# A change to a kernel

A Trainium2 kernel in Tile for eight cores. Each change is traced through the code before it is run; then its result is given, and at the end why.

## The inputs

From the reference program:

~~~python
kernel_name = 'mk_adj_preln_d1_adj_r2_35d757'
~~~

The reference program's inputs, by name, type and shape, before any split over the cores:

~~~text
x: bfloat16 [64, 128, 512]
adj: bfloat16 [64, 128, 128]
L0_gnn_n2e_q_w: bfloat16 [512, 512]
L0_gnn_n2e_q_b: bfloat16 [512]
L0_gnn_n2e_k_w: bfloat16 [512, 512]
L0_gnn_n2e_k_b: bfloat16 [512]
L0_gnn_n2e_v_w: bfloat16 [512, 512]
L0_gnn_n2e_v_b: bfloat16 [512]
L0_gnn_e2n_q_w: bfloat16 [512, 512]
L0_gnn_e2n_q_b: bfloat16 [512]
L0_gnn_e2n_k_w: bfloat16 [512, 512]
L0_gnn_e2n_k_b: bfloat16 [512]
L0_gnn_e2n_v_w: bfloat16 [512, 512]
L0_gnn_e2n_v_b: bfloat16 [512]
L0_gnn_norm1_g: bfloat16 [512]
L0_gnn_norm1_b: bfloat16 [512]
L0_gnn_norm2_g: bfloat16 [512]
L0_gnn_norm2_b: bfloat16 [512]
L0_gnn_norm3_g: bfloat16 [512]
L0_gnn_norm3_b: bfloat16 [512]
L0_gnn_ffn_w1: bfloat16 [2048, 512]
L0_gnn_ffn_b1: bfloat16 [2048]
L0_gnn_ffn_w2: bfloat16 [512, 2048]
L0_gnn_ffn_b2: bfloat16 [512]
~~~

## The kernel

This version passes the check below.

~~~python
from contextlib import ExitStack
from concourse import bass, mybir
from concourse.masks import make_identity
BF = mybir.dt.bfloat16
F32 = mybir.dt.float32
ALU = mybir.AluOpType
ACTF = mybir.ActivationFunctionType
AX = mybir.AxisListType
NB = 8
GB = 2
NG = NB // GB
GT = GB * 128
D = 512
H = 8
NEG = 1.0e30
EPS = 1e-5
P = "L0_gnn_"
W6 = ["n2e_q_w", "n2e_k_w", "n2e_v_w", "e2n_q_w", "e2n_k_w", "e2n_v_w"]
def input_shard_spec():
    ab = ("core_a", "core_b")
    spec = {
        "x": (("core_a", "core_b", "hbm"), None, None),
        "adj": (("core_a", "core_b", "hbm"), None, None),
    }
    for w in W6[3:] + ["ffn_w1", "ffn_w2"]:
        spec[P + w] = (ab, "hbm")
    return spec
def kernel(tc, ins, outs):
    nc = tc.nc
    out = outs[0]
    x, adj = ins["x"], ins["adj"]
    groups = [list(range(8))]
    def after(inst, dep):
        tc.add_manual_dep(inst.ins, dep.ins.name,
                          mybir.DependencyInfo(mybir.DependencyClass.NoSync, mybir.DependencyReason.SCHED_ONLY),
                          reason="order")
    with ExitStack() as es:
        const = es.enter_context(tc.tile_pool(name="const", bufs=1))
        gp = es.enter_context(tc.tile_pool(name="grp", bufs=2))
        wk = es.enter_context(tc.tile_pool(name="wk", bufs=3))
        st = es.enter_context(tc.tile_pool(name="st", bufs=6))
        ps = es.enter_context(tc.tile_pool(name="ps", bufs=2, space=bass.MemoryType.PSUM))
        xall = const.tile([128, NB, D], BF, name="xall")
        adjs = wk.tile([128, NB, 128], BF, name="adjs", tag="pr")
        raw01 = gp.tile([128, 2, 4, D], BF, name="raw01", tag="gT", bufs=2)
        raw2 = gp.tile([128, 2, 4, D], BF, name="raw2", tag="gT", bufs=2)
        raw = [raw01[:, 0], raw01[:, 1], raw2[:, 0]]
        def ld_raw(eng, j):
            eng.dma_start(out=raw[j], in_=ins[P + W6[j]][:, :].rearrange("(o p) i -> p o i", p=128))
        def ld_x(eng, a, b):
            eng.dma_start(out=xall[:, a:b, :], in_=x[a:b].rearrange("b t d -> t b d"))
        vrow = const.tile([48, 128], BF, name="vrow")
        vecs = ["n2e_q_b", "n2e_k_b", "e2n_q_b", "e2n_k_b", "norm1_g", "norm1_b", "norm2_g", "norm2_b"]
        def ld_vec(eng, j):
            eng.dma_start(out=vrow[4 * j:4 * j + 4, :], in_=ins[P + vecs[j]][:].rearrange("(o p) -> o p", p=128))
        bc = {}
        def ld_bc(eng, v):
            t = const.tile([128, D], BF, name="bc_" + v)
            eng.dma_start(out=t[:], in_=ins[P + v][:].rearrange("(o d) -> o d", o=1).to_broadcast([128, D]))
            bc[v] = t
        stg3 = const.tile([128, 3, 256], BF, name="stg3")
        ident = const.tile([128, 128], BF, name="ident")
        make_identity(nc, ident[:])
        sy = nc.sync
        ld_x(sy, 0, 1)
        ld_raw(sy, 0)
        ld_x(sy, 1, 2)
        ld_raw(sy, 1)
        for j in range(4):
            ld_vec(sy, j)
        ld_raw(sy, 2)
        ld_bc(sy, "n2e_v_b")
        sy.dma_start(out=adjs[:, 0:2], in_=adj[0:2, :, :].rearrange("b n e -> n b e"))
        for j in range(3):
            sy.dma_start(out=stg3[:, j, :], in_=ins[P + W6[3 + j]][:, :])
        ld_x(sy, 2, 4)
        for j in range(4, 8):
            ld_vec(sy, j)
        sy.dma_start(out=vrow[32:48, :], in_=ins[P + "ffn_b1"][:].rearrange("(o p) -> o p", p=128))
        stg1 = wk.tile([128, 4, 256], BF, name="stg1", tag="pr")
        sy.dma_start(out=stg1[:], in_=ins[P + "ffn_w1"][:, :].rearrange("(b p) i -> p b i", p=128))
        stg2 = wk.tile([128, 1024], BF, name="stg2", tag="pr")
        sy.dma_start(out=stg2[:], in_=ins[P + "ffn_w2"][:, :])
        sy.dma_start(out=adjs[:, 2:8], in_=adj[2:8, :, :].rearrange("b n e -> n b e"))
        ld_x(sy, 4, 8)
        for v in ["e2n_v_b", "norm2_g", "norm2_b", "ffn_b2", "norm3_g", "norm3_b"]:
            ld_bc(sy, v)
        mhalf = const.tile([128, 1], F32, name="mhalf")
        nc.vector.memset(mhalf[:], -0.5)
        act0 = const.tile([128, 1], F32, name="act0")
        nc.scalar.activation(act0[:], mhalf[:], ACTF.Exp)
        warm = ps.tile([128, 4, 128], F32, name="warm", tag="av", bufs=1)
        for _ in range(8):
            nc.tensor.matmul(warm[:], ident[:], ident[:].rearrange("p (o n) -> p o n", o=1).to_broadcast([128, 4, 128]),
                             start=True, stop=True)
        def tp8(dst, blocks, eng, tag="tp"):
            t = ps.tile([128, 8, 128], BF, name="tp", tag=tag, bufs=3 if tag == "S" else 2)
            for i, b in enumerate(blocks):
                nc.tensor.transpose(t[:, i, :], b, ident[:])
            if eng is nc.scalar:
                return eng.copy(dst, t[:, 0:len(blocks), :])
            return eng.tensor_copy(dst, t[:, 0:len(blocks), :])
        def stats(src, k):
            s6 = st.tile([128, 6], F32, name="s6", tag="s6" + k)
            nc.vector.bn_stats(s6[:], src)
            mv = st.tile([128, 2], F32, name="mv", tag="mv" + k)
            nc.vector.bn_aggr(mv[:], s6[:])
            ve = st.tile([128, 1], F32, name="ve", tag="ve" + k)
            nc.vector.tensor_scalar(ve[:], mv[:, 1:2], EPS, None, ALU.add)
            rs = st.tile([128, 1], F32, name="rs", tag="rs" + k)
            nc.gpsimd.tensor_tensor(rs[:], ve[:], mhalf[:], ALU.pow)
            return mv, rs
        def transpose512(src, dst, scale=None, bias=None):
            t = ps.tile([128, 4, 128], BF, name="tp", tag="tp", bufs=2)
            for kc in range(4):
                nc.tensor.transpose(t[:, kc, :], src[:, kc * 128:(kc + 1) * 128], ident[:])
            if scale is None:
                nc.scalar.copy(dst, t[:])
            else:
                for kc in range(4):
                    nc.vector.tensor_scalar(dst[:, kc, :], t[:, kc, :], scale[:, kc:kc + 1], bias[:, kc:kc + 1],
                                            ALU.mult, ALU.add)
        G = [dict() for _ in range(NG)]
        def ln0(g):
            e = G[g]
            e["h"] = gp.tile([128, GB, D], BF, name="h", tag="h", bufs=4)
            e["hT"] = gp.tile([128, 4, GT], BF, name="hT", tag="hT", bufs=3)
            for b in range(GB):
                bg = g * GB + b
                mv, rs = stats(xall[:, bg, :], "0")
                nmr = st.tile([128, 1], F32, name="nmr")
                nc.vector.tensor_scalar(nmr[:], mv[:, 0:1], rs[:], -1.0, ALU.mult, ALU.mult)
                nc.scalar.activation(e["h"][:, b, :], xall[:, bg, :], ACTF.Relu, bias=nmr[:], scale=rs[:])
                transpose512(e["h"][:, b, :], e["hT"][:, :, b * 128:(b + 1) * 128])
        wqkv = [const.tile([128, 4, 4, 128], BF, name=f"wqkv{j}") for j in range(3)]
        wT = const.tile([128, 8, 768], BF, name="wT")
        w1T = const.tile([128, 8, 1024], BF, name="w1T")
        w2T = const.tile([128, 8, 1024], BF, name="w2T")
        def local_w(j):
            for kp in range(2):
                tp8(wqkv[j][:, 2 * kp:2 * kp + 2].rearrange("p k o d -> p (k o) d"),
                    [raw[j][:, oc, kc * 128:(kc + 1) * 128] for kc in (2 * kp, 2 * kp + 1) for oc in range(4)],
                    nc.vector if kp else nc.scalar, "S")
        ln0(0)
        local_w(0)
        vcol = const.tile([128, 48], F32, name="vcol")
        def ld_vcol(a, b):
            vt = ps.tile([128, 48], BF, name="vt", tag="tp", bufs=2)
            nc.tensor.transpose(vt[:, 0:b - a], vrow[a:b, :], ident[a:b, a:b])
            nc.vector.tensor_copy(vcol[:, a:b], vt[:, 0:b - a])
        qbs = const.tile([128, 2, 4], F32, name="qbs")
        kb = [vcol[:, 4:8], vcol[:, 12:16]]
        lng = [vcol[:, 16:20], vcol[:, 24:28]]
        lnb = [vcol[:, 20:24], vcol[:, 28:32]]
        fb1 = vcol[:, 32:48]
        local_w(1)
        ld_vcol(0, 48)
        nc.vector.tensor_scalar(qbs[:, 0, :], vcol[:, 0:4], 0.125, None, ALU.mult)
        nc.vector.tensor_scalar(qbs[:, 1, :], vcol[:, 8:12], 0.125, None, ALU.mult)
        mb = const.tile([128, NB, 128], BF, name="mb")
        nc.vector.tensor_scalar(mb[:, 0:2], adjs[:, 0:2], 1.0, NEG, ALU.subtract, ALU.mult)
        local_w(2)
        def wl1(j, kc, oc):
            return wqkv[j][:, kc, oc, :]
        def wr1(j, kc):
            return wqkv[j][:, kc, :, :]
        def wl2(j, kc, oc):
            o = j * 256 + (kc % 2) * 128
            return wT[:, oc * 2 + kc // 2, o:o + 128]
        def wr2(j, kc):
            o = j * 256 + (kc % 2) * 128
            return wT[:].rearrange("p (oc hh) f -> p hh oc f", hh=2)[:, kc // 2, :, o:o + 128]
        def w1l(kc, hc):
            o = (hc % 4) * 256 + (kc % 2) * 128
            return w1T[:, (hc // 4) * 2 + kc // 2, o:o + 128]
        def w2r(hc):
            o = (hc % 8) * 128
            return w2T[:].rearrange("p (oc hh) f -> p hh oc f", hh=2)[:, hc // 8, :, o:o + 128]
        def proj_T(dst, wl, src, scale, bias):
            for op in range(2):
                pt = ps.tile([128, 2, GT], F32, name="lin", tag="lin", bufs=2)
                for o in range(2):
                    for kc in range(4):
                        nc.tensor.matmul(pt[:, o, :], wl(kc, 2 * op + o), src[:, kc, :], start=kc == 0, stop=kc == 3)
                for o in range(2):
                    oc = 2 * op + o
                    nc.scalar.activation(dst[:, oc, :], pt[:, o, :], ACTF.Identity, bias=bias[:, oc:oc + 1], scale=scale)
                yield
        def proj_V(dst, wr, src, b, vb):
            pt = ps.tile([128, D], F32, name="lin", tag="lin", bufs=2)
            for kc in range(4):
                nc.tensor.matmul(pt[:], src[:, kc, b * 128:(b + 1) * 128], wr(kc), start=kc == 0, stop=kc == 3)
            nc.vector.tensor_tensor(dst[:, b, :], pt[:], vb[:], ALU.add)
            yield
        def score(qT, kT, b, bg, transposed_mask, gate):
            tk = slice(b * 128, (b + 1) * 128)
            pr = wk.tile([128, H, 128], BF, name="pr")
            sm = st.tile([128, H], F32, name="sm")
            nm = st.tile([128, H], F32, name="nm")
            sp = [ps.tile([128, 4, 128], F32, name=f"S{e}", tag="S", bufs=3) for e in range(2)]
            for e in range(2):
                if transposed_mask:
                    nc.tensor.matmul(sp[e][:], mb[:, bg, :],
                                     ident[:].rearrange("p (o n) -> p o n", o=1).to_broadcast([128, 4, 128]),
                                     start=True, stop=False)
                else:
                    nc.tensor.matmul(sp[e][:], ident[:], mb[:, bg:bg + 1, :].to_broadcast([128, 4, 128]),
                                     start=True, stop=False)
            for c in range(4):
                for e in range(2):
                    r = slice(e * 64, e * 64 + 64)
                    nc.tensor.matmul(sp[e][:, c, :], qT[r, c, tk], kT[r, c, tk], start=False, stop=c == 3)
            for e in range(2):
                nc.vector.tensor_reduce(nm[:, e * 4:e * 4 + 4], sp[e][:], AX.X, ALU.max, negate=True)
                for c in range(4):
                    k = e * 4 + c
                    ex = nc.scalar.activation(pr[:, k, :], sp[e][:, c, :], ACTF.Exp, bias=nm[:, k:k + 1], scale=1.0,
                                              accum_out=sm[:, k:k + 1])
                    if gate is not None:
                        after(ex, gate)
            return pr, sm, ex
        def av_ln(pr, sm, v, b, res):
            pT = wk.tile([128, H, 128], BF, name="pT")
            tp8(pT[:], [pr[:, k, :] for k in range(8)], nc.vector)
            rc = st.tile([128, H], F32, name="rc")
            nc.vector.reciprocal(rc[:], sm[:])
            av = ps.tile([128, 4, 2, 64], F32, name="av", tag="av", bufs=1)
            for c in range(4):
                for e in range(2):
                    h = 2 * c + e
                    nc.tensor.matmul(av[:, c, e, :], pT[:, e * 4 + c, :], v[:, b, h * 64:h * 64 + 64], start=True, stop=True)
            o = wk.tile([128, D], BF, name="o")
            rcb = rc[:].rearrange("p (e c o) -> p c e o", e=2, o=1).to_broadcast([128, 4, 2, 64])
            nc.vector.tensor_tensor(o[:].rearrange("p (c e k) -> p c e k", c=4, e=2), av[:], rcb, ALU.mult)
            r_ = wk.tile([128, D], BF, name="r_")
            nc.vector.tensor_tensor(r_[:], o[:], res, ALU.add)
            mv, rs = stats(r_[:], "a")
            z = wk.tile([128, D], BF, name="z", bufs=6)
            nc.vector.tensor_scalar(z[:], r_[:], mv[:, 0:1], rs[:], ALU.subtract, ALU.mult)
            return z
        def proj0(g):
            e = G[g]
            for nm_ in ("q1", "k1", "q2"):
                e[nm_] = gp.tile([128, 4, GT], BF, name=nm_, tag=nm_, bufs=3)
            e["v1"] = gp.tile([128, GB, D], BF, name="v1", tag="v1", bufs=3)
            yield from proj_T(e["q1"], lambda kc, oc: wl1(0, kc, oc), e["hT"], 0.125, qbs[:, 0, :])
            yield from proj_T(e["k1"], lambda kc, oc: wl1(1, kc, oc), e["hT"], 1.0, kb[0])
            for b in range(GB):
                yield from proj_V(e["v1"], lambda kc: wr1(2, kc), e["hT"], b, bc["n2e_v_b"])
        def projq2(g):
            e = G[g]
            yield from proj_T(e["q2"], lambda kc, oc: wl2(0, kc, oc), e["hT"], 0.125, qbs[:, 1, :])
        def ffn1(g, gate):
            e = G[g]
            e["gT"] = gp.tile([128, 16, GT], BF, name="gT", tag="gT", bufs=2)
            for hp in range(8):
                pt = ps.tile([128, 2, GT], F32, name="lin", tag="lin", bufs=2)
                for o in range(2):
                    for kc in range(4):
                        mm = nc.tensor.matmul(pt[:, o, :], w1l(kc, 2 * hp + o), e["nT"][:, kc, :], start=kc == 0, stop=kc == 3)
                        if gate is not None:
                            after(mm, gate)
                for o in range(2):
                    hc = 2 * hp + o
                    ge = nc.scalar.activation(e["gT"][:, hc, :], pt[:, o, :], ACTF.Gelu, bias=fb1[:, hc:hc + 1], scale=1.0)
                    if gate is not None:
                        after(ge, gate)
                e["ge"] = ge
                yield
        def ffn2(g):
            e = G[g]
            def chunk(b, q):
                bg = g * GB + b
                c = slice(q * 128, q * 128 + 128)
                i0 = nc.gpsimd.tensor_tensor(e["nb"][:, b, c], e["z2"][b][:, c], bc["norm2_g"][:, c], ALU.mult)
                nc.gpsimd.tensor_tensor(e["nb"][:, b, c], e["nb"][:, b, c], b2s[:, c], ALU.add)
                i1 = nc.gpsimd.tensor_tensor(xall[:, bg, c], xall[:, bg, c], bc["norm3_b"][:, c], ALU.add)
                for i in (i0, i1):
                    after(i, e["ge"])
            for b in range(GB):
                bg = g * GB + b
                tk = slice(b * 128, (b + 1) * 128)
                pt = ps.tile([128, D], F32, name="lin", tag="lin", bufs=2)
                for hc in range(16):
                    nc.tensor.matmul(pt[:], e["gT"][:, hc, tk], w2r(hc), start=hc == 0, stop=hc == 15)
                    if hc % 4 == 3:
                        chunk(b, hc // 4)
                        if hc < 15:
                            yield
                r3 = wk.tile([128, D], BF, name="r3")
                nc.vector.tensor_tensor(r3[:], pt[:], e["nb"][:, b, :], ALU.add)
                mv, rs = stats(r3[:], "f")
                t = wk.tile([128, D], BF, name="t")
                nc.vector.scalar_tensor_tensor(t[:], r3[:], mv[:, 0:1], bc["norm3_g"][:], ALU.subtract, ALU.mult)
                nc.vector.scalar_tensor_tensor(xall[:, bg, :], t[:], rs[:], xall[:, bg, :], ALU.mult, ALU.add)
                send(bg)
                yield
        fills = []
        def fill(n):
            while n > 0 and fills:
                try:
                    next(fills[0])
                    n -= 1
                except StopIteration:
                    fills.pop(0)
        def run(gen):
            for _ in gen:
                pass
        def tick(g, f1, nf):
            e = G[g]
            gate = G[g - 1]["ex2"] if g else None
            e["eT"] = gp.tile([128, 4, GT], BF, name="eT", tag="eT", bufs=2)
            e["k2"] = gp.tile([128, 4, GT], BF, name="k2", tag="k2", bufs=2)
            e["v2"] = gp.tile([128, GB, D], BF, name="v2", tag="v2", bufs=2)
            e["nT"] = gp.tile([128, 4, GT], BF, name="nT", tag="nT", bufs=3)
            e["nb"] = gp.tile([128, GB, D], BF, name="nb", tag="nb", bufs=4)
            sc = []
            for b in range(GB):
                sc.append(score(e["q1"], e["k1"], b, g * GB + b, True, None))
            fill(nf[0])
            z = [None] * GB
            f1g = ffn1(f1, sc[-1][2]) if f1 is not None else iter(())
            z[0] = av_ln(sc[0][0], sc[0][1], e["v1"], 0, e["h"][:, 0, :])
            fill(nf[1])
            z[1] = av_ln(sc[1][0], sc[1][1], e["v1"], 1, e["h"][:, 1, :])
            def some(n):
                for _ in range(n):
                    next(f1g, None)
            some(3)
            transpose512(z[0][:], e["eT"][:, :, 0:128], lng[0], lnb[0])
            some(3)
            transpose512(z[1][:], e["eT"][:, :, 128:256], lng[0], lnb[0])
            some(2)
            run(f1g)
            ge = G[f1]["ge"] if f1 is not None else None
            if g == 0:
                nc.vector.tensor_scalar(mb[:, 2:8], adjs[:, 2:8], 1.0, NEG, ALU.subtract, ALU.mult)
            run(proj_T(e["k2"], lambda kc, oc: wl2(1, kc, oc), e["eT"], 1.0, kb[1]))
            sc = []
            for b in range(GB):
                sc.append(score(e["q2"], e["k2"], b, g * GB + b, False, ge))
                run(proj_V(e["v2"], lambda kc: wr2(2, kc), e["eT"], b, bc["e2n_v_b"]))
            e["ex2"] = sc[-1][2]
            fill(nf[2])
            for b in range(GB):
                z[b] = av_ln(sc[b][0], sc[b][1], e["v2"], b, e["h"][:, b, :])
                fill(nf[3 + b])
            for b in range(GB):
                transpose512(z[b][:], e["nT"][:, :, b * 128:(b + 1) * 128], lng[1], lnb[1])
                e["z2"] = e.get("z2", []) + [z[b]]
                fill(nf[5 + b])
        NSB = 2
        fins = [nc.dram_tensor(f"fin{i}", [8, 128, D], BF) for i in range(NB - NSB)]
        fsb = [const.tile([128, 8, D], BF, name=f"fsb{i}") for i in range(NSB)]
        aps = [f[:, :, :] for f in fins] + [f[:] for f in fsb]
        snd3 = const.tile([128, 6, 128], BF, name="snd3")
        snd1 = wk.tile([128, 8, 128], BF, name="snd1", tag="pT")
        snd2 = wk.tile([128, 8, 128], BF, name="snd2", tag="pT")
        cc = es.enter_context(tc.collective(replica_groups=groups, shared_outs=[wT[:], w1T[:], w2T[:]] + aps, sems=3 + NB))
        tp8(snd3[:], [stg3[:, j, c * 128:(c + 1) * 128] for j in range(3) for c in range(2)], nc.vector)
        incs = []
        def gather(k, dst, src):
            incs.append(cc.remote_dma_broadcast_einops(dst[:], src[:].rearrange("p a o -> p (a o)"),
                                                       remote_sem=cc.sems[k], repeat="R p f -> S p R f"))
        gather(0, wT, snd3)
        tp8(snd1[:], [stg1[:, b, c * 128:(c + 1) * 128] for b in range(4) for c in range(2)], nc.vector)
        gather(1, w1T, snd1)
        tp8(snd2[:], [stg2[:, c * 128:(c + 1) * 128] for c in range(8)], nc.vector)
        gather(2, w2T, snd2)
        run(proj0(0))
        for k, dst in enumerate([wT, w1T, w2T]):
            cc.wait_inc(cc.sems[k], incs[k], acquire=[dst[:]])
        ln0(1)
        b2s = const.tile([128, D], BF, name="b2s")
        nc.vector.tensor_tensor(b2s[:], bc["norm2_b"][:], bc["ffn_b2"][:], ALU.add)
        ovd = out[:, :, :].rearrange("(r b) t d -> b r t d", r=8)
        ovs = out[:, :, :].rearrange("(r b) t d -> b t r d", r=8)
        def send(bg):
            f = aps[bg]
            dram = bg < NB - NSB
            inc = cc.remote_dma_broadcast_einops(f, xall[:, bg, :], remote_sem=cc.sems[3 + bg],
                                                 repeat="R p f -> S R p f" if dram else "R p f -> S p R f")
            cc.wait_inc(cc.sems[3 + bg], inc, acquire=[f])
            nc.sync.dma_start(out=(ovd if dram else ovs)[bg], in_=f)
        def ln0g(g):
            ln0(g)
            return
            yield
        fills.extend([projq2(0), proj0(1), ln0g(2), projq2(1), proj0(2), projq2(2)])
        tick(0, None, [4, 2, 4, 3, 3, 3, 3])
        fills.extend([ln0g(3)])
        fills.append(proj0(3))
        fills.append(projq2(3))
        fills.append(ffn2(0))
        tick(1, 0, [3, 2, 4, 3, 3, 2, 2])
        fill(100)
        fills.append(ffn2(1))
        tick(2, 1, [0, 0, 2, 1, 1, 1, 0])
        fills.append(ffn2(2))
        tick(3, 2, [3, 0, 3, 2, 2, 1, 0])
        fill(100)
        run(ffn1(3, G[3]["ex2"]))
        run(ffn2(3))
~~~

## The check

Each version is built for the chip and then run in the instruction-level simulator with its race detector on. The run must end, and the outputs must be finite and agree with the reference within bounds. A version can fail by a data race, a semaphore race, a deadlock, NaN or inf, wrong values, a read of memory that it has not written, or a refusal by the build. The simulator fills memory that was never written with NaN and refuses most reads of bytes that still belong to an earlier tile. Tile gives a tile its slot at its first write; tiles of one tag take their slots in the order in which the code first writes them, while other ready work may be reordered; a deadlock over slots is found when the kernel is built. The race detector takes semaphore waits and drains, with what follows from them, as order. Queue order serves between TensorE's matmuls and transposes, except in the row-tile case below; on another engine it does not order a compute instruction's write after an earlier compute instruction's read, whatever the distance. It also counts as data races, when nothing orders them, two engines on one PSUM bank and 32-partition quadrant, reads included; two matmuls from different row tiles of one tiling mode into one bank and quadrant; and two Pool instructions in which different Q7 cores both read or both write the same 16 partitions, the cores being counted from each operand's start partition. A wait on an engine's compute instruction covers its earlier compute instructions. Most reads of SBUF or PSUM bytes last written under another tensor's name are refused, padding included.

## Change 1, to the kernel above

~~~diff
--- before.py
+++ after.py
@@ -219,7 +219,7 @@
                     if gate is not None:
                         after(ex, gate)
             return pr, sm, ex
-        def av_ln(pr, sm, v, b, res):
+        def av_ln(pr, sm, v, b, res, zt):
             pT = wk.tile([128, H, 128], BF, name="pT")
             tp8(pT[:], [pr[:, k, :] for k in range(8)], nc.vector)
             rc = st.tile([128, H], F32, name="rc")
@@ -235,14 +235,14 @@
             r_ = wk.tile([128, D], BF, name="r_")
             nc.vector.tensor_tensor(r_[:], o[:], res, ALU.add)
             mv, rs = stats(r_[:], "a")
-            z = wk.tile([128, D], BF, name="z", bufs=6)
+            z = wk.tile([128, D], BF, name=zt, tag=zt, bufs=3 if zt == "z1" else 4)
             nc.vector.tensor_scalar(z[:], r_[:], mv[:, 0:1], rs[:], ALU.subtract, ALU.mult)
             return z
         def proj0(g):
             e = G[g]
             for nm_ in ("q1", "k1", "q2"):
-                e[nm_] = gp.tile([128, 4, GT], BF, name=nm_, tag=nm_, bufs=3)
-            e["v1"] = gp.tile([128, GB, D], BF, name="v1", tag="v1", bufs=3)
+                e[nm_] = gp.tile([128, 4, GT], BF, name=nm_, tag=nm_, bufs=2)
+            e["v1"] = gp.tile([128, GB, D], BF, name="v1", tag="v1", bufs=2)
             yield from proj_T(e["q1"], lambda kc, oc: wl1(0, kc, oc), e["hT"], 0.125, qbs[:, 0, :])
             yield from proj_T(e["k1"], lambda kc, oc: wl1(1, kc, oc), e["hT"], 1.0, kb[0])
             for b in range(GB):
@@ -306,49 +306,77 @@
         def run(gen):
             for _ in gen:
                 pass
-        def tick(g, f1, nf):
-            e = G[g]
-            gate = G[g - 1]["ex2"] if g else None
+        def alloc(g):
+            e = G[g]
             e["eT"] = gp.tile([128, 4, GT], BF, name="eT", tag="eT", bufs=2)
             e["k2"] = gp.tile([128, 4, GT], BF, name="k2", tag="k2", bufs=2)
             e["v2"] = gp.tile([128, GB, D], BF, name="v2", tag="v2", bufs=2)
-            e["nT"] = gp.tile([128, 4, GT], BF, name="nT", tag="nT", bufs=3)
-            e["nb"] = gp.tile([128, GB, D], BF, name="nb", tag="nb", bufs=4)
+            e["nT"] = gp.tile([128, 4, GT], BF, name="nT", tag="nT", bufs=2)
+            e["nb"] = gp.tile([128, GB, D], BF, name="nb", tag="nb", bufs=3)
+            e["z1"] = [None] * GB
+            e["z2"] = [None] * GB
+        gate = [None]
+        def s1(g, b):
+            e = G[g]
+            return score(e["q1"], e["k1"], b, g * GB + b, True, gate[0])
+        def s2(g, b):
+            e = G[g]
+            return score(e["q2"], e["k2"], b, g * GB + b, False, gate[0])
+        def a1(g, b, sc):
+            e = G[g]
+            e["z1"][b] = av_ln(sc[0], sc[1], e["v1"], b, e["h"][:, b, :], "z1")
+        def a2(g, b, sc):
+            e = G[g]
+            e["z2"][b] = av_ln(sc[0], sc[1], e["v2"], b, e["h"][:, b, :], "z2")
+        def eT(g, b):
+            transpose512(G[g]["z1"][b][:], G[g]["eT"][:, :, b * 128:(b + 1) * 128], lng[0], lnb[0])
+        def nT(g, b):
+            transpose512(G[g]["z2"][b][:], G[g]["nT"][:, :, b * 128:(b + 1) * 128], lng[1], lnb[1])
+        def kv2(g):
+            e = G[g]
+            yield from proj_T(e["k2"], lambda kc, oc: wl2(1, kc, oc), e["eT"], 1.0, kb[1])
+            for b in range(GB):
+                yield from proj_V(e["v2"], lambda kc: wr2(2, kc), e["eT"], b, bc["e2n_v_b"])
+        def tick(t):
+            n = t + 1
+            jobs = []
+            for b in range(GB):
+                if n < NG:
+                    jobs.append((s1, a1, n, b))
+                jobs.append((s2, a2, t, b))
             sc = []
-            for b in range(GB):
-                sc.append(score(e["q1"], e["k1"], b, g * GB + b, True, None))
-            fill(nf[0])
-            z = [None] * GB
-            f1g = ffn1(f1, sc[-1][2]) if f1 is not None else iter(())
-            z[0] = av_ln(sc[0][0], sc[0][1], e["v1"], 0, e["h"][:, 0, :])
-            fill(nf[1])
-            z[1] = av_ln(sc[1][0], sc[1][1], e["v1"], 1, e["h"][:, 1, :])
-            def some(n):
-                for _ in range(n):
-                    next(f1g, None)
+            for k, (S, A, g, b) in enumerate(jobs):
+                sc.append(S(g, b))
+                fill(2)
+                if k:
+                    _, A, g, b = jobs[k - 1]
+                    A(g, b, sc[k - 1])
+                    fill(2)
+            fill(1)
+            f = ffn1(t - 1, sc[-1][2]) if t else iter(())
+            def some(m):
+                if t:
+                    for _ in range(m):
+                        next(f, None)
+                else:
+                    fill(m)
+            some(2)
+            if n < NG:
+                eT(n, 0)
+            some(1)
+            _, A, g, b = jobs[-1]
+            A(g, b, sc[-1])
+            if n < NG:
+                eT(n, 1)
+            some(1)
+            nT(t, 0)
+            some(1)
+            if n < NG:
+                run(kv2(n))
+            nT(t, 1)
             some(3)
-            transpose512(z[0][:], e["eT"][:, :, 0:128], lng[0], lnb[0])
-            some(3)
-            transpose512(z[1][:], e["eT"][:, :, 128:256], lng[0], lnb[0])
-            some(2)
-            run(f1g)
-            ge = G[f1]["ge"] if f1 is not None else None
-            if g == 0:
-                nc.vector.tensor_scalar(mb[:, 2:8], adjs[:, 2:8], 1.0, NEG, ALU.subtract, ALU.mult)
-            run(proj_T(e["k2"], lambda kc, oc: wl2(1, kc, oc), e["eT"], 1.0, kb[1]))
-            sc = []
-            for b in range(GB):
-                sc.append(score(e["q2"], e["k2"], b, g * GB + b, False, ge))
-                run(proj_V(e["v2"], lambda kc: wr2(2, kc), e["eT"], b, bc["e2n_v_b"]))
-            e["ex2"] = sc[-1][2]
-            fill(nf[2])
-            for b in range(GB):
-                z[b] = av_ln(sc[b][0], sc[b][1], e["v2"], b, e["h"][:, b, :])
-                fill(nf[3 + b])
-            for b in range(GB):
-                transpose512(z[b][:], e["nT"][:, :, b * 128:(b + 1) * 128], lng[1], lnb[1])
-                e["z2"] = e.get("z2", []) + [z[b]]
-                fill(nf[5 + b])
+            if t:
+                gate[0] = G[t - 1]["ge"]
         NSB = 2
         fins = [nc.dram_tensor(f"fin{i}", [8, 128, D], BF) for i in range(NB - NSB)]
         fsb = [const.tile([128, 8, D], BF, name=f"fsb{i}") for i in range(NSB)]
@@ -386,18 +414,40 @@
             ln0(g)
             return
             yield
-        fills.extend([projq2(0), proj0(1), ln0g(2), projq2(1), proj0(2), projq2(2)])
-        tick(0, None, [4, 2, 4, 3, 3, 3, 3])
-        fills.extend([ln0g(3)])
-        fills.append(proj0(3))
-        fills.append(projq2(3))
-        fills.append(ffn2(0))
-        tick(1, 0, [3, 2, 4, 3, 3, 2, 2])
+        for g in range(NG):
+            alloc(g)
+        fills.extend([proj0(1), ln0g(2), projq2(0)])
+        sc = [s1(0, 0)]
+        fill(2)
+        sc.append(s1(0, 1))
+        a1(0, 0, sc[0])
+        fill(2)
+        a1(0, 1, sc[1])
+        fill(1)
+        eT(0, 0)
+        fill(1)
+        eT(0, 1)
+        fill(2)
+        run(kv2(0))
+        fills.extend([projq2(1), proj0(2), ln0g(3)])
+        tick(0)
         fill(100)
-        fills.append(ffn2(1))
-        tick(2, 1, [0, 0, 2, 1, 1, 1, 0])
-        fills.append(ffn2(2))
-        tick(3, 2, [3, 0, 3, 2, 2, 1, 0])
+        fills.extend([projq2(2), proj0(3)])
+        tick(1)
         fill(100)
-        run(ffn1(3, G[3]["ex2"]))
+        fills.extend([ffn2(0), projq2(3)])
+        tick(2)
+        fill(100)
+        fills.extend([ffn2(1)])
+        tick(3)
+        fill(100)
+        f, h = ffn2(2), ffn1(3, None)
+        for _ in range(4):
+            next(f)
+        for _ in range(4):
+            next(h)
+            next(h)
+            next(f, None)
+        run(f)
+        run(h)
         run(ffn2(3))
~~~

### Trace

1. The hunks in order.
 - `av_ln` gains `zt`; tag "z" with 6 buffers becomes "z1" with 3 and "z2" with 4.
 - `proj0`: tags q1, k1, q2 and v1 go from 3 buffers to 2.
 - The old `tick(g, f1, nf)` goes. `alloc`, the helpers `s1`, `s2`, `a1`, `a2`, `eT`, `nT`, `kv2` and a new `tick(t)` replace it; nT goes from 3 to 2 and nb from 4 to 3. The new tick interleaves side-1 scores of group t+1 with side-2 scores of group t.
 - Lines removed with the old tick: the two scores, the projections, `run(f1g)`, and the block `if g == 0:` that writes `mb[:, 2:8]` from `adjs[:, 2:8]`.
 - The driver: a prologue for group 0, four ticks, and an interleaved tail of `ffn2(2)` with `ffn1(3, None)`.

2. Space. Per partition, q1, k1, q2, v1, nT and nb each drop one 2048-byte buffer, and z grows from six to seven buffers of 1024 bytes. The total shrinks by about 11 KiB. PSUM tags are untouched: S 3, tp 2, lin 2, av 1, which is 8 banks. Nothing is refused for space.

3. Does the prologue have its inputs ready? `proj0(0)` ran in setup, so q1, k1 and v1 of group 0 exist. Fills are `[proj0(1), ln0g(2), projq2(0)]`, with 6, 0 and 2 yields. The prologue asks for 2+2+1+1+2 = 8, so q1(1), k1(1), v1(1), hT(2) and q2(0) are all traced before `tick(0)`. `run(kv2(0))` reads wT after `cc.wait_inc(cc.sems[k], incs[k], acquire=[dst[:]])`. Operands other than the mask are in place.

4. Two-buffer tags. q1(2) is first written in tick 0 by `proj0(2)` and needs q1(0), whose last readers are `s1(0, 0)` and `s1(0, 1)` in the prologue. q1(3) comes in tick 1, after `s1(1, ·)` in tick 0. q2(2) comes in tick 1, after `s2(0, ·)` in tick 0; q2(3) comes in tick 2, after `s2(1, ·)`. v1(2) follows `a1(0, ·)`. hT has three slots, and hT(3) follows `projq2(0)`. nT(2) in tick 2 follows `ffn1(0)` in tick 1, and nT(3) follows `ffn1(1)`. Every needed release has its readers earlier in the code, so these tags cannot block.

5. Could z2 with 4 slots deadlock? Tick 2: `a2(2, 0)` writes the fifth tile after fills of 2+2+2+2 = 8, and `ffn2(0)` yields 8 times, so both z2(0, ·) are fully read. Tick 3 has only two jobs: fill(2), fill(2), then `a2(3, 0)`. Four yields of `ffn2(1)` finish b = 0, so z2(1,0) is free. Then fill(2) and fill(1) bring the count to 7, and b = 1 still lacks its chunk q = 3. `a2(3, 1)` now writes the eighth tile while z2(1,1), (2,0), (2,1) and (3,0) are live.

6. The missing reader of z2(1,1) is `i0 = nc.gpsimd.tensor_tensor(e["nb"][:, b, c], e["z2"][b][:, c], ...)`, traced in `fill(100)` after tick 3. It needs only z2(1,1), a constant and nb(1), which already has its slot, plus the order after `G[1]["ge"]` from tick 2. It does not depend on z2(3,1), so it is ready work that can be scheduled ahead of the blocked write. No cycle closes. z1 holds at most two live tiles of three.

7. ffn1 trips. Ticks 1 to 3 call `some` with 2, 1, 1, 1 and 3, eight in all, which is the eight `hp` trips; `e["ge"]` is then final for `gate[0] = G[t - 1]["ge"]`. gT(2) in tick 3 needs gT(0), read by `ffn2(0)` and drained by the fills inside tick 2. gT(3) in the tail needs gT(1), drained after tick 3. The tail draws four times two trips from `h`, and eight nexts from `f`, before `ffn2(3)`. These counts agree.

8. Score buffers. The job order S0, S1, A0, S2, A1, S3, A2, A3 keeps two pr tiles live against three slots, which adjs, stg1 and stg2 hold first. With its later reader gone, adjs ends at its last DMA write, so its slot still frees. S has three banks with two per score; the third score's tiles await exps that already stand in the code.

9. Now the removed block: who writes mb? The remaining write is `nc.vector.tensor_scalar(mb[:, 0:2], adjs[:, 0:2], 1.0, NEG, ALU.subtract, ALU.mult)`. The other, for `mb[:, 2:8]`, was in the old tick. Is it put back in `alloc`, the prologue, the new tick or the tail? The added lines hold no write to mb and no read of adjs. The load `adjs[:, 2:8]` remains, but nothing consumes it.

10. First readers by hand. The prologue's `s1(0, 0)` and `s1(0, 1)` have bg = 0 and 1, which are written. In `tick(0)`, n = 1 and the first job is `(s1, a1, 1, 0)`, so bg = 1·2+0 = 2. `score` issues `nc.tensor.matmul(sp[e][:], mb[:, bg, :], ident..., start=True, stop=False)` with mb[:, 2, :] as the stationary operand. Its 128 columns, 256 bytes per partition, were never written. The third job reads bg = 3 the same way; in tick 1, s2(1, ·) reads bg 2 and 3 again and s1(2, ·) reads bg 4 and 5, and ticks 2 and 3 go on to bg 7.

11. Could other data stand in those bytes? mb is a const tile with one buffer and its own name, so no earlier tile fills it. The memory holds the NaN fill. The matmul would carry NaN into both S banks, then through the max and exp into z1, k2, v2 and the outputs of groups 1 to 3.

12. Ranking. No slot deadlock or ordering fault was found, and the slot counts close. The read of the unwritten `mb[:, 2, :]` at the first score of `tick(0)` happens on every schedule. The NaN is its consequence, so the forecast is that the check stops on a read of memory never written, with NaN as the other face of the same fault.

Verdict before the run: it reads memory that it has not written, or goes out of bounds (chance of passing: 2 in 100).

### Result

The version read memory that it had not written, or went out of bounds.

~~~text
concourse.bass_interp.WorkerFailure: Worker process crashed during simulation: 2 (exit code 1), 3 (exit code 1), 5 (exit code 1), 6 (exit code 1), 7 (exit code 1), 8 (exit code 1)
Worker 2 raised RuntimeError: Attempt to read data for sbuf tensor mb_261 (id: 44) accessed memory that's uninitialized
(The other workers' errors are in this exception's `raised`, and on stderr.)
~~~

## Trying a fix

Steps 9 and 10 found it: `mb_261` in worker 2's message is `mb`, whose columns 2 to 7 lost their only write when the `if g == 0:` block went. The repair restores that write before `tick(0)`, whose `s1(1, 0)` reads `mb[:, 2, :]` first; the prologue reads only 0 and 1.

~~~diff
--- before.py
+++ after.py
@@ -429,4 +429,5 @@
         eT(0, 1)
         fill(2)
+        nc.vector.tensor_scalar(mb[:, 2:8], adjs[:, 2:8], 1.0, NEG, ALU.subtract, ALU.mult)
         run(kv2(0))
         fills.extend([projq2(1), proj0(2), ln0g(3)])
~~~

Every mask block 2 to 7 is now written before its first reader in the code. No tile is added. `adjs` again holds its "pr" slot until this read, but the read needs only its DMA and sits after the two prologue scores, as in the passing kernel, so no slot cycle should close. The failing version already built; what remains is a later fault that the unwritten mask hid, and the traced counts for q, v, z and gT show none. Chance of passing: 91 in 100.

The patched version passed the check.

The run confirms that the missing mask write was the fault and that no second one lay behind it; it was not run on a chip. What the try calls columns 2 to 7 are blocks 2 to 7 of the middle dimension of `mb`, of 128 columns each. The patch cures the fault: those blocks hold the adjacency mask again before `tick(0)` reads them. It adds only the order that this data needs, and gives up no part of the new interleaving. No other place needs mending.

## Why change 1 failed

The rule, from the check's description, is that a version can fail by a read of memory that it has not written, as it did here at the matmul's read of `mb`; `mb` is a const tile with a name of its own, so nothing else could fill its bytes. Before the change the old `tick` wrote blocks 2 to 7 when g was 0, ahead of the side-1 scores of group 1. That the first block met was bg = 2 is likely, since the message gives no index.

A chip would be harmed too, by the code alone: scores of six of the eight blocks would take whatever those SBUF bytes held in place of the mask. The chip case was not run.

The trace in hindsight. Steps 9 and 10 decided it: the added lines hold no write to `mb`, and `tick(0)` starts with bg = 2.

Step 8 is loose. Its job order "S0, S1, A0, S2, A1, S3, A2, A3" holds for ticks 0 to 2; `tick(3)` has n = 4, no s1 jobs, and two jobs. Its remark that adjs "ends at its last DMA write" is not exact either: the write of `mb[:, 0:2]` reads `adjs[:, 0:2]` and is traced after that DMA, so the slot also waits for that read. The read stands before every score, so the conclusion that the slot frees holds.

The slot doubts of steps 4, 5, 6 and 8 are settled for the builder: the failing version reached simulation, and the patched version passed.

To carry over. When a loop body is rewritten whole, list the writes inside the old body, one-time writes such as an `if g == 0:` block among them, and for each slice they filled that is still read, find a writer before its first read.
